# A change to a kernel

A Trainium2 kernel in raw Bass. Each change is traced through the code before it is run; then its result is given, and at the end why.

## The inputs

From the reference program:

~~~python
kernel_name = 'mk_gnn_resnorm_d4_gnn_r8_5e785b'
~~~

The reference program's inputs, by name, type and shape:

~~~text
x: float32 [1024, 512]
src: int32 [32768]
dst: int32 [32768]
L0_gnn_weight: float32 [512, 512]
L0_gnn_bias: float32 [512]
L1_gnn_W1: float32 [512, 512]
L1_gnn_b1: float32 [512]
L1_gnn_W2: float32 [512, 512]
L1_gnn_b2: float32 [512]
L1_gnn_W3: float32 [512, 512]
L1_gnn_b3: float32 [512]
L2_gnn_Wq: float32 [512, 512]
L2_gnn_bq: float32 [512]
L2_gnn_Wk: float32 [512, 512]
L2_gnn_bk: float32 [512]
L2_gnn_Wv: float32 [512, 512]
L2_gnn_bv: float32 [512]
L3_gnn_W1: float32 [512, 512]
L3_gnn_b1: float32 [512]
L3_gnn_W2: float32 [512, 512]
L3_gnn_b2: float32 [512]
~~~

## The kernel

This version passes the check below. Parts that the changes do not touch are left out, as marked.

~~~python
from contextlib import ExitStack
import concourse.bass as bass
from concourse import mybir
ALU = mybir.AluOpType
ACT = mybir.ActivationFunctionType
AX = mybir.AxisListType
F32 = mybir.dt.float32
F32R = mybir.dt.float32r
BF16 = mybir.dt.bfloat16
I32 = mybir.dt.int32
I16 = mybir.dt.int16
U16 = mybir.dt.uint16
P = 128
# ... lines 14 to 27 left out
HALF = 4
ZEROED = 5
def gnn_kernel(nc, x, src, dst, w0, b0, w1, b1, w2, b2, w3, b3, wq, bq, wk, bk, wv, bv, v1, c1, v2, c2, out):
    N, D = x.shape
    E = src.shape[0]
    NB = N // P
    FB = D // P
# ... lines 35 to 42 left out
    with ExitStack() as ctx:
        place = [(nc.sbuf_base + 63) // 64 * 64]
        def region(size):
            start = place[0]
            place[0] += (size + 31) // 32 * 32
            assert place[0] <= nc.sbuf_usable_end
            return start
        def at(name, start, shape, dt):
            return nc.alloc_sbuf_tensor_at(name, shape, dt, offset=start)
        def sb(name, shape, dt):
            size = {F32: 4, F32R: 4, I32: 4, BF16: 2, I16: 2, U16: 2}[dt]
            for n in shape[1:]:
                size *= n
            return at(name, region(size), shape, dt)
        def sem(name):
            return ctx.enter_context(nc.semaphore(name))
        W = D * FB * 4
        at_adj = region(NB * N * 4)
        adj = at("adj", at_adj, [P, NB, N], F32R)
# ... lines 62 to 70 left out
        r1 = region(4 * W)
# ... lines 72 to 76 left out
        v1_sb = at("v1_sb", r1, [P, FB, D], F32)
        v2_sb = at("v2_sb", r1 + W, [P, FB, D], F32)
        xt = at("xt", r1 + 2 * W, [P, FB, N], F32)
        y3_hi = at("y3_hi", r1 + 2 * W, [P, NB, D], F32R)
        r2 = region(4 * W)
# ... lines 82 to 92 left out
        gt3 = at("gt3", r2, [P, FB, N], F32)
# ... lines 94 to 98 left out
        tt_sums = at("tt_sums", r0, [P, 3, 2, D], F32)
        xt_sums = at("xt_sums", r1, [P, 3, 2, D], F32)
# ... lines 101 to 104 left out
        key_rows = at("key_rows", r3 + 2 * W + 8192, [G, 3, GE], F32)
        keyed = at("keyed", r3 + 2 * W, [P, CPG * G], F32)
        lo16 = at("lo16", r3 + 2 * W + 4096, [P, G, BY_DVE], I16)
        key16 = at("key16", r3 + 2 * W + 4608, [P, G, CPG], I16)
        apart = at("apart", r3 + 2 * W + 8192, [P, 3, CPG - BY_DVE, P], BF16)
        link = at("link", r3 + 2 * W, [P, NB, N], BF16)
        deg_row = at("deg_row", r3 + 2 * W, [1, N], F32)
        yb = (at("yb_hi", r3, [P, NB, D], F32R), at("yb_lo", r3 + 2 * W, [P, NB, D], F32R))
        rows_b = at("rows_b", r3 + 2 * W, [P, NB, D], F32)
        vv = at("vv", r3, [P, NB, D], F32)
        tt = at("tt", r3 + 2 * W, [P, FB, N], F32)
        rest_l3 = at("rest_l3", r3, [P, NB, N], F32R)
        r4 = region(W)
        wv_sb = at("wv_sb", r4, [P, FB, D], F32)
        hidden = at("hidden", r4, [P, 4, D], F32)
        probt = at("probt", r4, [P, 2, NB, P], F32)
        at_keys = region(2 * CPG * G * 4)
        edge_key = at("edge_key", at_keys, [P, 2, CPG * G], F32)
        grow = at("grow", at_keys, [2, D], F32)
        fold_rows = nc.dram_tensor("fold_rows", [2, D], F32, kind="Internal").ap()
        degrees_kept = nc.dram_tensor("degrees_kept", [1, N], F32, kind="Internal").ap()
        bias0 = sb("bias0", [P, D], F32)
        bias3 = sb("bias3", [P, D], F32)
# ... lines 128 to 136 stand in the diff
        ones2 = sb("ones2", [P, 2], F32R)
        col_lo = sb("col_lo", [P, P], I16)
        col_key = at("col_key", r3 + 2 * W + 14336, [P, KEYS, PAIR], I16)
        col_near = at("col_near", r3 + 2 * W + 15872, [P, P, BY_DVE], I16)
        span_at = sb("span_at", [P, ROUNDS], F32)
        bcol = sb("bcol", [P, 4, FB], F32)
        brow = sb("brow", [4 * FB, P], F32)
# ... lines 144 to 156 left out
        dinv = sb("dinv", [P, 2, NB], F32)
# ... lines 158 to 166 left out
        bank = ctx.enter_context(nc.psum_tensor("bank", [P, 8, 512], F32))
# ... lines 168 to 170 left out
        w_in = {k: sem("w_in_" + k) for k in ("q", "k", "2", "3", "1", "v", "v1", "v2")}
# ... lines 172 to 206 left out
        deg_set, dinv_set = sem("deg_set"), sem("dinv_set")
        hi_set, lo_set = sem("hi_set"), sem("lo_set")
        hs_done = sem("hs_done")
        act_out, dve_out = sem("act_out"), sem("dve_out")
        var_set, rstd_set = sem("var_set"), sem("rstd_set")
        normed = sem("normed")
        biased = sem("biased")
# ... lines 214 to 219 stand in the diff
        probs_set = sem("probs_set")
        probs_turned = sem("probs_turned")
        probt_set = sem("probt_set")
        mixed = sem("mixed")
        mixed_out = sem("mixed_out")
        stored = sem("stored")
        def each(kind, h=0):
# ... lines 227 to 231 left out
        along = {n: pair + xw_units(n, n + 1) for n, pair in enumerate(TURNS)}
# ... lines 233 to 236 left out
        upto = {kind: n + 1 for n, (kind, _, _) in enumerate(UNITS)}
        ORDER = []
        for n, (kind, _, _) in enumerate(UNITS):
            if kind in ("tb", "bw"):
                ORDER += [(m, k) for k in range(4) for m in (n, n + 1)]
            elif kind == "xw":
# ... lines 243 to 267 left out
        BEHIND = [m for m in range(ALONG, len(ORDER) - 4) if ORDER[m][0] <= UA]
        REST = [m for m in range(ALONG, len(ORDER) - 4) if ORDER[m][0] > UA]
        assert len(BEHIND) + len(REST) == len(ORDER) - 4 - ALONG and len(REST) >= 4
        def unit_bank(n):
            if n == NU - 1:
                return bank[:, HALF + 3, :]
            return bank[:, n % 4 + (HALF if n <= UA else 0), :]
# ... lines 275 to 281 stand in the diff
            return (act_out if who == "A" else dve_out), n
        TILES = [h * HALF + i for i in range(HALF) for h in range(2)]
        def tile_of(n):
            return TILES[n % NB] if n // NB == 2 else n % NB
        PARTS = [(of, n, m) for of in "tv" for m in ("M1", "M2") for n in range(2)]
        PARTS += [(of, n, m) for of in "tv" for m in ("M6", "M7", "M5", "M3", "M4") for n in range(2)]
# ... lines 288 to 293 stand in the diff
            who = "A" if part[2] == "M1" else "D"
            taken[who] += 2 if part[2] == "M5" else 1
# ... lines 296 to 310 stand in the diff
                    "S1": sums[:, 0], "S2": sums[:, 1], "S4": sums[:, 2]}
        LEFT = {"M1": "A11", "M2": "A12", "M3": "S4", "M4": "A22", "M5": "S1", "M6": "S2", "M7": "S3"}
        block = ctx.enter_context(nc.Block())
        def wview(w):
            return w.rearrange("(c p) n -> p c n", p=P)
        @block.sync
        def _(sp):
            sp.dma_start(edge_rows[:, 0, :], dst.rearrange("(g e) -> g e", e=GE)).then_inc(edges_in, 16)
            sp.dma_start(edge_rows[:, 1, :], src.rearrange("(g e) -> g e", e=GE)).then_inc(edges_in, 16)
            for h in range(2):
                sp.dma_start(xs[:, HALF * h:HALF * (h + 1), :],
                             x[h * D:(h + 1) * D, :].rearrange("(b p) d -> p b d", p=P)).then_inc(x_in[h], 16)
                if h == 0:
                    for k in range(FB):
                        sp.dma_start(w0_sb[:, k, :], w0[k * P:(k + 1) * P, :]).then_inc(w0_in[k], 16)
            sp.dma_start(wq_sb[:], wview(wq)).then_inc(w_in["q"], 16)
            sp.dma_start(wk_sb[:], wview(wk)).then_inc(w_in["k"], 16)
            for n, b in enumerate((bq, bk, b1, b2)):
                sp.dma_start(brow[n * FB:(n + 1) * FB, :], b.rearrange("(c p) -> c p", p=P)).then_inc(cols_in, 16)
            for t, b in ((bias0, b0), (bias3, b3), (biasv, bv), (biasc1, c1)):
                sp.dma_start(t[:], b.partition_broadcast(P)).then_inc(rows_in, 16)
            sp.dma_start(w1_sb[:], wview(w1)).then_inc(w_in["1"], 16)
            sp.wait_ge(unit_done, upto["wqT"])
            sp.dma_start(w2_sb[:], wview(w2)).then_inc(w_in["2"], 16)
            sp.wait_ge(unit_done, upto["wkT"])
            sp.dma_start(w3_sb[:], wview(w3)).then_inc(w_in["3"], 16)
            sp.dma_start(wv_sb[:], wview(wv)).then_inc(w_in["v"], 16)
            sp.wait_ge(unit_out, NU)
            sp.dma_start(fold_rows[:, :], grow[:]).then_inc(fold_kept, 16)
            sp.wait_ge(fold_kept, 16)
            for n, t in enumerate((fold1, fold2)):
                sp.dma_start(t[:], fold_rows[n, :].partition_broadcast(P)).then_inc(fold_in, 16)
            sp.wait_ge(row_out, 1)
            sp.dma_start(degrees_kept[:], deg_row[0:1, :]).then_inc(deg_kept, 16)
# ... lines 345 to 351 stand in the diff
            for j in range(NB - 1):
                sp.wait_ge(normed, 3 * NB + j + 1)
                sp.dma_start(out[j * P:(j + 1) * P, :], xs[:, j, :]).then_inc(stored, 16)
            for n, cols in enumerate((low_cols, high_cols)):
                sp.wait_ge(normed, 4 * NB + n)
                sp.dma_start(out[N - P:N, cols], xs[:, NB - 1, cols]).then_inc(stored, 16)
            sp.wait_ge(stored, 16 * (NB + 1))
        @block.gpsimd
        def _(pool):
            chain = [0]
            def then(ins):
                chain[0] += 1
                ins.then_inc(pool_set, 1)
                pool.wait_ge(pool_set, chain[0])
            then(nc.gpsimd.memset(ident[:], 0.0))
            then(nc.gpsimd.affine_select(out=ident[:], in_=ident[:], compare_op=ALU.not_equal, fill=1.0,
# ... lines 368 to 383 left out
            nc.gpsimd.tensor_tensor(bqb[:], bcol[:, 0, :], bcol[:, 1, :], ALU.mult).then_inc(bqb_set, 1)
            for h in range(NB):
# ... lines 386 to 390 left out
                nc.gpsimd.tensor_tensor(sym[:, h, own], sym[:, h, own].bitcast(F32), ident[:],
                                        ALU.add).then_inc(sym_set, 1)
            for h in range(NB):
                own = slice(h * P, (h + 1) * P)
                pool.wait_ge(adj_copied, h + 1)
                nc.gpsimd.tensor_tensor(adj[:, h, own], adj[:, h, own].bitcast(F32), ident[:],
                                        ALU.add).then_inc(adj_set, 1)
# ... lines 398 to 407 left out
            nc.gpsimd.tensor_tensor(dinv[:, 1, :], degs[:, 1, :], mhalf[:], ALU.pow).then_inc(dinv_set, 1)
            inverse_roots(HALF, NB)
            for j in range(NB):
                pool.wait_ge(lo_set, NB + j + 1)
                nc.gpsimd.tensor_tensor(xs[:, j, :], xs[:, j, :], bias3[:], ALU.add).then_inc(biased, 1)
            def left_sums(w, sums, done):
                h = D // 2
                then(nc.gpsimd.tensor_tensor(sums[:, 0], w[:, 0:2, h:D], w[:, 2:4, h:D], ALU.add))
                then(nc.gpsimd.tensor_tensor(sums[:, 1], sums[:, 0], w[:, 0:2, 0:h], ALU.subtract))
                nc.gpsimd.tensor_tensor(w[:, 0:2, h:D], w[:, 0:2, 0:h], w[:, 0:2, h:D], ALU.subtract)
                nc.gpsimd.tensor_tensor(sums[:, 2], w[:, 2:4, 0:h], sums[:, 1], ALU.subtract).then_inc(done, 1)
            pool.wait_ge(hs_done, HALF * 6)
            left_sums(mfold, m_sums, m_summed)
            pool.wait_ge(hs_done, HALF * 8)
            pool.wait_ge(w_in["v"], 16)
            left_sums(wv_sb, wv_sums, wv_summed)
            inverse_roots(NB, 2 * NB)
            def masks(m):
                if m >= 2:
                    pool.wait_ge(peak_set, m - 1)
                then(nc.gpsimd.tensor_scalar(mask[:, m % 2, :], count[:, TILES[m], 0:N], 1.0, None, ALU.min))
                nc.gpsimd.tensor_scalar(away[:, m % 2, :], mask[:, m % 2, :], -1.0, -NEG,
                                        ALU.add, ALU.mult).then_inc(masks_set, 1)
# ... lines 431 to 433 left out
            pool.wait_ge(hs_done, HALF * 12)
            pool.wait_ge(rows_in, 16 * 4)
            for m in range(NB):
                j = TILES[m]
                pool.wait_ge(rr_set, j + 1)
                nc.gpsimd.tensor_tensor(xs[:, j, :], xs[:, j, :], biasv[:], ALU.add).then_inc(mix_biased, 1)
            for m in range(2, 6):
                masks(m)
            inverse_roots(2 * NB, 2 * NB + 3)
            masks(6)
            masks(7)
            inverse_roots(2 * NB + 3, 3 * NB)
            pool.wait_ge(rows_in, 16 * 5)
            for m in range(NB):
# ... lines 448 to 453 stand in the diff
            def piece(m):
                n, k = ORDER[m]
                kind, f, h = UNITS[n]
                to = unit_bank(n)
                if k == 0 and n >= 4:
                    pe.wait_ge(unit_out, n - 3 if n < NU - 1 else UA + 1)
# ... lines 460 to 462 left out
                cols = slice(k * P, (k + 1) * P)
                rows = slice(f * P, (f + 1) * P)
                if kind == "xT":
                    pe.wait_ge(x_in[h], 16)
                    mm = pe.transpose(to[:, cols], xs[:, 4 * h + k, rows], ident[:])
                elif kind in ("wqT", "wkT", "w1T"):
                    w = {"wqT": wq_sb, "wkT": wk_sb, "w1T": w1_sb}[kind]
                    pe.wait_ge(w_in[kind[1]], 16)
                    mm = pe.transpose(to[:, cols], w[:, k, rows], ident[:])
                elif kind == "bT":
# ... lines 473 to 475 left out
                    mm = pe.transpose(to[:, 0:4 * FB], brow[:], ident[0:4 * FB, 0:4 * FB])
# ... lines 477 to 493 left out
                elif kind == "bw":
                    pe.wait_ge(w_in["2"], 16)
# ... lines 496 to 502 left out
                elif kind == "w12":
                    pe.wait_ge(w_in["2"], 16)
                    pe.wait_ge(unit_out, upto["w1T"])
                    mm = pe.matmul(to, w2_sb[:, k, rows], w1t[:, k, :], start=first, stop=last)
                elif kind == "wf":
                    pe.wait_ge(w_in["3"], 16)
# ... lines 509 to 566 left out
            def turn_links(h):
# ... lines 568 to 571 left out
                to = bank[:, HALF + h % 3, :].bitcast(BF16)
# ... lines 573 to 583 left out
            def rows_step(s, mat, y, lo_from, more=None, before={}):
                for k in range(NB):
# ... lines 586 to 590 left out
                    for b in range(HALF):
# ... lines 592 to 594 left out
                        to = bank[:, HALF * (s % 2) + b, :]
# ... lines 596 to 600 left out
                        if k == NB - 1:
                            mm.then_inc(hs_done, 1)
            def cols_part(s, ks, mat, y, lo_from, more, order):
                half = slice((s % 2) * D, (s % 2 + 1) * D)
                for n in ks:
                    k = order[n]
                    pe.wait_ge(lo_set, lo_from + n + 1)
                    for f in range(FB):
                        if n == 0:
                            bank_free(s, f)
                        to = bank[:, HALF * (s % 2) + f, :]
                        for m in [mat] + ([more] if more is not None else []):
                            for part in range(2):
                                mm = pe.matmul(to, y[part][:, k, f * P:(f + 1) * P], m[:, k, half],
                                               start=n == 0 and part == 0 and m is mat,
                                               stop=n == NB - 1 and part == 1 and (more is None or m is more))
                        if n == NB - 1:
                            mm.then_inc(hs_done, 1)
            def cols_steps(s, mat, y, lo_from, more=None, order=range(NB)):
                for ks in (range(HALF), range(HALF, NB)):
                    for half in range(2):
                        cols_part(s + half, ks, mat, y, lo_from, more, order)
            def part_taken(part):
                who, n = taken_at[part]
                pe.wait_ge(act_parts if who == "A" else dve_parts, n)
            def bank_free(s, b):
                if s == 0:
                    if b == 0:
                        pe.wait_ge(counted, 1)
                elif s == 1:
                    if b == 2:
# ... lines 632 to 643 stand in the diff
                    pe.wait_ge(*freed(s - 2, b))
            def by_cols(g):
                return lambda k, j: g[:, k, j * P:(j + 1) * P]
            def weight_step(s, half, g, w, g_from):
# ... lines 648 to 659 stand in the diff
            def degree_row(mat, first):
                for half in range(2):
                    for k in range(NB):
                        mm = pe.matmul(bank[0:2, first + half, :], ones2[:], mat[:, k, half * D:(half + 1) * D],
                                       start=k == 0, stop=k == NB - 1)
                mm.then_inc(row_summed, 1)
            def degree_cols(turn, to):
                pe.wait_ge(row_out, turn + 1)
                for j in range(NB):
                    mm = pe.matmul(bank[:, to, j:j + 1], deg_row[0:1, j * P:(j + 1) * P], ones[0:1, 0:1],
                                   start=True, stop=True)
                mm.then_inc(deg_summed, 1)
            def turn_step(s, half, norms):
                for f in range(FB):
                    bank_free(s, f)
                    for b in range(HALF):
                        j = HALF * half + b
                        pe.wait_ge(normed, norms + j + 1)
                        mm = pe.transpose(bank[:, HALF * (s % 2) + f, b * P:(b + 1) * P],
                                          xs[:, j, f * P:(f + 1) * P], ident[:])
                    mm.then_inc(hs_done, 1)
# ... lines 681 to 699 left out
            with pe.If(big > 0):
                pe.wait_ge(rest_set, 1)
                pe.wait_ge(*freed(0, 2))
# ... lines 703 to 706 left out
            def layer1(mats):
                more = mats[1] if len(mats) > 1 else None
                cols_steps(2, adj, yb, NB, more)
                for half in range(2):
                    weight_step(4 + half, half, lambda k, j: gt1[:, j, k, :], wfold, 2 + half)
                for s, y, lo_from in ((6, ya, 2 * NB), (8, yb, 3 * NB)):
                    for half in range(2):
                        rows_step(s + half, adj, y, lo_from, more)
            with pe.If(big < 1):
# ... lines 716 to 741 stand in the diff
                elif of == "s" and m == "M2":
# ... lines 743 to 749 stand in the diff
                            mm = pe.matmul(to[:, i * D // 2:(i + 1) * D // 2], b[:, k, rows], a[:, k, :],
                                           start=k == 0, stop=k == 1)
                else:
                    for k in range(2):
                        mm = pe.matmul(to, a[:, k, n * P:(n + 1) * P], b[:, k, :], start=k == 0, stop=k == 1)
                mm.then_inc(part_done, 1)
            def turn_probs(m):
                pe.wait_ge(probs_set, m + 1)
                if m == 0:
                    for part in PARTS[BEFORE_SCORES:BEFORE_SCORES + HALF]:
                        part_taken(part)
                else:
                    pe.wait_ge(probt_set, m)
                for j in range(NB):
                    mm = pe.transpose(bank[:, HALF + j // 4, (j % 4) * P:(j % 4 + 1) * P],
                                      score[:, m % 4, j * P:(j + 1) * P], ident[:])
                mm.then_inc(probs_turned, 1)
            def mix(m):
# ... lines 768 to 770 left out
                for j in range(NB):
                    mm = pe.matmul(bank[:, 6 + m % 2, :], probt[:, m % 2, j, :], vv[:, j, :],
# ... lines 773 to 775 left out
            for n in range(4):
                part(*PARTS[n])
            turn_step(11, 1, NB)
            for n in range(4, part_at["s", 1, "M4"]):
                part(*PARTS[n])
            turn_probs(0)
            for n in (2, 3):
                for m in ("M1", "M2", "M6"):
                    part("s", n, m)
# ... lines 785 to 787 left out
                part("s", n, "M7")
                part("s", n, "M5")
                turn_probs(2 * n - 2)
                mix(2 * n - 3)
                part("s", n, "M3")
                part("s", n, "M4")
                turn_probs(2 * n - 1)
            for m in range(4, NB):
                mix(m)
                if m < 6:
# ... lines 798 to 808 stand in the diff
                pe.wait_ge(rest_set, 2)
                layer3([adj, rest_l3])
        @block.scalar
        def _(act):
            def copy_unit(n):
                kind, f, h = UNITS[n]
                at_bank = unit_bank(n)
# ... lines 816 to 818 left out
                if kind == "xT":
                    ins = nc.scalar.copy(x0t[:, f, h * D:(h + 1) * D], at_bank)
                elif kind == "bT":
                    ins = nc.scalar.copy(bcol[:].rearrange("p n c -> p (n c)"), at_bank[:, 0:4 * FB])
                elif kind == "m":
                    ins = nc.scalar.mul(mfold[:, f, :], at_bank, SCALE)
                elif kind == "tb":
                    nc.scalar.mul(tb[:], at_bank[:, 0:FB], SCALE)
                    ins = nc.scalar.mul(c0[:, 0:FB], at_bank[:, FB:2 * FB], SCALE)
                elif kind == "u":
                    ins = nc.scalar.mul(urow[:], at_bank, SCALE)
                elif kind == "bw":
# ... lines 831 to 834 left out
                else:
                    to = {"wqT": wqt, "wkT": wkt, "xw": xw, "w1T": w1t, "w12": w12t,
# ... lines 837 to 855 left out
            nc.scalar.copy(edge_key[:, 0:2, :].rearrange("p a g -> p (a g)"), bank[:, 2, :]).then_inc(edge_set, 1)
# ... lines 857 to 887 left out
            def copy_adj(k):
                act.wait_ge(counted, 1)
                nc.scalar.copy(adj[:, k, :], count[:, k, 0:N]).then_inc(adj_copied, 1)
            def high0(k):
                act.wait_ge(dinv0_set, k + 1)
                nc.scalar.activation(ya[0][:, k, :], xw[:, k, :], ACT.Copy, scale=dinv[:, 0, k:k + 1]).then_inc(hi_set, 1)
# ... lines 894 to 909 left out
            def copy_cols(s, half, to, bias=None):
                for f in range(FB):
                    act.wait_ge(hs_done, s * HALF + f + 1)
                    at_bank = bank[:, HALF * (s % 2) + f, :]
                    to_f = to[:, f, half * D:(half + 1) * D]
                    if bias is None:
                        nc.scalar.copy(to_f, at_bank).then_inc(act_out, 1)
                    else:
                        nc.scalar.activation(to_f, at_bank, ACT.Identity, bias=bias[:, f:f + 1]).then_inc(act_out, 1)
            def high(y, k, of):
                nc.scalar.activation(y[0][:, k, :], of, ACT.Copy, scale=dinv[:, 1, k:k + 1]).then_inc(hi_set, 1)
# ... lines 921 to 924 left out
            for half in range(2):
                for f in range(FB):
                    act.wait_ge(hs_done, (2 + half) * HALF + f + 1)
                    nc.scalar.copy(gt1[:, half * HALF:(half + 1) * HALF, f, :],
                                   bank[:, HALF * half + f, :].rearrange("p (b c) -> p b c", c=P)).then_inc(act_out, 1)
            for s, y, rows in ((4, ya, rows_a), (6, yb, rows_b)):
                for k in range(NB):
                    act.wait_ge(*freed(s + k // HALF, k % HALF))
                    high(y, k, rows[:, k, :])
            def first_part(of, n):
                act.wait_ge(part_done, part_at[of, n, "M1"])
                if of == "s" and n >= 2:
                    act.wait_ge(probs_turned, 2 * n - 3)
                nc.scalar.copy(block_of(of, n, "C12"), as_rows(of, bank[:, bank_of((of, n, "M1")), :])).then_inc(act_parts, 1)
# ... lines 939 to 943 left out
            def copy_probs(m):
# ... lines 945 to 947 left out
                nc.scalar.copy(probt[:, m % 2, :, :].rearrange("p j q -> p (j q)"),
                               bank[:, HALF:HALF + 2, :].rearrange("p a b -> p (a b)")).then_inc(probt_set, 1)
# ... lines 950 to 957 left out
            first_part("v", 1)
            first_part("s", 0)
            first_part("s", 1)
            exponents(0)
            copy_probs(0)
            first_part("s", 2)
# ... lines 964 to 969 left out
            first_part("s", 3)
# ... lines 971 to 974 left out
                    copy_probs(5)
            copy_probs(6)
            for m in range(EAGER):
                high3(m)
            copy_probs(7)
            for m in range(EAGER, NB):
# ... lines 981 to 992 stand in the diff
            chain = [0]
            def then(ins):
                chain[0] += 1
                ins.then_inc(dve_set, 1)
                dve.wait_ge(dve_set, chain[0])
            then(V.memset(count[:, 0:ZEROED, :].bitcast(F32), 0.0))
# ... lines 999 to 1004 left out
            then(V.tensor_reduce(group_lim[:, 1, :], by_span, AX.X, ALU.max))
            for n in range(SPANS):
                of_span = slice(n * PAIR * P, (n + 1) * PAIR * P)
                ins = V.tensor_scalar(key_rows[:, 2, of_span], edge_rows[:, 0, of_span], group_lim[:, 0, n:n + 1], None,
                                      ALU.subtract)
            ins.then_inc(rows_set, 1)
            then(V.tensor_tensor(group_lim[:, 2, :], group_lim[:, 1, :], group_lim[:, 0, :], ALU.subtract))
            dve.wait_ge(const_set, 1)
            for n in range(2 * SPANS):
                ins = V.tensor_scalar(group_dia[:, n, :], ident[0:G, 0:G],
                                      group_lim[:, 2 * (n // SPANS), n % SPANS:n % SPANS + 1], None, ALU.mult)
# ... lines 1016 to 1019 left out
            V.tensor_tensor(keyed[:], bank[:, 3, 0:CPG * G], edge_key[:, 1, :], ALU.add).then_inc(win_added, 1)
# ... lines 1021 to 1023 left out
            V.tensor_copy(group_row[:].rearrange("p a g -> p (a g)"), bank[:, 0, 0:2 * SPANS * G]).then_inc(win_added, 1)
# ... lines 1025 to 1086 left out
            def low(n, y, of, scale):
                k = n % NB
                dve.wait_ge(hi_set, n + 1)
                V.scalar_tensor_tensor(out=y[1][:, k, :], in0=of, scalar=scale, in1=y[0][:, k, :].bitcast(F32),
                                       op0=ALU.mult, op1=ALU.subtract).then_inc(lo_set, 1)
            for h in range(NB):
                V.tensor_scalar(link[:, h, :], count[:, h, 0:N], 1.0, None, ALU.min).then_inc(link_set, 1)
# ... lines 1094 to 1106 left out
            for j in range(NB):
                V.tensor_tensor(xs[:, j, :], xs[:, j, :], bias0[:], ALU.add).then_inc(biased, 1)
            def moments(n):
# ... lines 1110 to 1112 left out
                V.tensor_scalar(veps[:, j:j + 1], mv[:, j, 1:2], EPS, None, ALU.add).then_inc(var_set, 1)
            def added(n, s, of_bias, scale):
                j, b = n % NB, n % HALF
                dve.wait_ge(hs_done, HALF * s + b + 1)
                dve.wait_ge(biased, of_bias)
                V.scalar_tensor_tensor(out=xs[:, j, :], in0=bank[:, HALF * (s % 2) + b, :],
                                       scalar=dinv[:, scale, j:j + 1], in1=xs[:, j, :],
                                       op0=ALU.mult, op1=ALU.add).then_inc(dve_out, 1)
            def residual(n, s, of_bias, scale):
                added(n, s, of_bias, scale)
                dve.wait_ge(*freed(s, n % HALF))
                moments(n)
            def normalise(n):
                j = tile_of(n)
                dve.wait_ge(rstd_set, n + 1)
                V.tensor_scalar(xs[:, j, :], xs[:, j, :], mv[:, j, 0:1], rstd[:, j:j + 1],
                                ALU.subtract, ALU.mult).then_inc(normed, 1)
            def make_rest(rest, turn):
                for h in range(NB):
                    own = slice(h * P, (h + 1) * P)
                    V.tensor_tensor(rest[:, h, :], count[:, h, 0:N], adj[:, h, :].bitcast(F32),
                                    ALU.subtract).then_inc(rest_part, 1)
                    dve.wait_ge(rest_part, turn * NB + h + 1)
                    ins = V.tensor_tensor(rest[:, h, own], rest[:, h, own].bitcast(F32), ident[:], ALU.add)
# ... lines 1137 to 1151 left out
            with dve.If(big > 0):
                dve.wait_ge(hs_done, 2 * HALF)
# ... lines 1154 to 1157 left out
                V.tensor_tensor(degs[:, 1, :], bank[:, 3, 0:NB], degs[:, 1, :], ALU.add).then_inc(deg_out, 1)
# ... lines 1159 to 1166 left out
            for j in range(HALF, NB):
                dve.wait_ge(*freed(1, j - HALF))
# ... lines 1169 to 1175 left out
            for n, y, rows, fold in ((0, ya, rows_a, fold2), (1, yb, rows_b, fold1)):
                for k in range(NB + 1):
                    if k < NB:
                        dve.wait_ge(hs_done, (4 + 2 * n) * HALF + k + 1)
                        V.scalar_tensor_tensor(out=rows[:, k, :], in0=bank[:, k, :],
                                               scalar=dinv[:, 1, k:k + 1], in1=fold[:],
                                               op0=ALU.mult, op1=ALU.add).then_inc(dve_out, 1)
# ... lines 1183 to 1191 left out
            def add_part(of, n, m, to, own, f=None):
                dve.wait_ge(part_done, part_at[of, n, m])
                at_bank = as_rows(of, bank[:, bank_of((of, n, m)), :])
                to, own = block_of(of, n, to), block_of(of, n, own)
                if f is not None and of == "t":
                    ins = V.scalar_tensor_tensor(out=to, in0=at_bank, scalar=tb[:, f + n:f + n + 1], in1=own,
                                                 op0=ALU.add, op1=ALU.add)
                else:
                    ins = V.tensor_tensor(to, at_bank, own, ALU.add)
                ins.then_inc(dve_parts, 1)
            def own_done(of, n, m, more=0):
                dve.wait_ge(dve_parts, taken_at[of, n, m][1] + more)
            def m2(of, n):
                who, count_ = taken_at[of, n, "M1"]
                dve.wait_ge(act_parts, count_)
                add_part(of, n, "M2", "C11", "C12", 0)
            def m6(of, n):
                add_part(of, n, "M6", "C12", "C12")
            def m7(of, n):
                if of == "s" and n >= 2:
                    dve.wait_ge(probs_turned, 2 * n - 2)
                own_done(of, n, "M6")
                add_part(of, n, "M7", "C21", "C12", 2)
            def m5(of, n):
                own_done(of, n, "M7")
                add_part(of, n, "M5", "C22", "C21")
                add_part(of, n, "M5", "C12", "C12")
            def m3(of, n):
                own_done(of, n, "M5")
                add_part(of, n, "M3", "C12", "C12", 0)
            def m4(of, n):
                add_part(of, n, "M4", "C21", "C21")
            def row_terms(first, last):
                for j in range(first, last):
# ... lines 1226 to 1228 left out
                    V.tensor_scalar(rr[:, j:j + 1], rr[:, j:j + 1], c0[:, FB:FB + 1], None, ALU.add).then_inc(rr_set, 1)
# ... lines 1230 to 1232 left out
            dve.wait_ge(*freed(11, 1))
            V.tensor_tensor(xt_sums[:, 0], xt[:, 0:2, D:N], xt[:, 0:2, 0:D], ALU.subtract).then_inc(xt_summed, 1)
            dve.wait_ge(*freed(11, 3))
            dve.wait_ge(xt_summed, 1)
            V.tensor_tensor(xt_sums[:, 1], xt[:, 2:4, D:N], xt_sums[:, 0], ALU.subtract).then_inc(xt_summed, 1)
            V.tensor_tensor(xt[:, 0:2, D:N], xt[:, 2:4, D:N], xt[:, 0:2, D:N], ALU.subtract).then_inc(xt_summed, 1)
            dve.wait_ge(xt_summed, 2)
            V.tensor_tensor(xt_sums[:, 2], xt[:, 2:4, 0:D], xt_sums[:, 1], ALU.subtract).then_inc(xt_summed, 1)
# ... lines 1241 to 1252 left out
            V.tensor_tensor(tt_sums[:, 2], tt[:, 2:4, 0:D], tt_sums[:, 1], ALU.subtract).then_inc(tt_summed, 1)
# ... lines 1254 to 1256 left out
            def mask_scores(m):
# ... lines 1258 to 1265 left out
                V.tensor_scalar(peak[:, 1, t:t + 1], peak[:, 0, t:t + 1], -1.0, None, ALU.mult).then_inc(peak_set, 1)
            def attended(m):
# ... lines 1268 to 1272 left out
                V.scalar_tensor_tensor(out=xs[:, t, :], in0=bank[:, 6 + m % 2, :], scalar=esum[:, 1, t:t + 1],
                                       in1=xs[:, t, :], op0=ALU.mult, op1=ALU.add).then_inc(mixed_out, 1)
                dve.wait_ge(mixed_out, m + 1)
                moments(2 * NB + m)
            def low3(m):
                t = TILES[m]
                dve.wait_ge(hi_set, 4 * NB + m + 1)
                V.scalar_tensor_tensor(out=y3[1][:, t, :], in0=xs[:, t, :], scalar=dinv[:, 1, t:t + 1],
                                       in1=y3[0][:, t, :].bitcast(F32), op0=ALU.mult, op1=ALU.subtract).then_inc(lo_set, 1)
# ... lines 1282 to 1291 left out
            for n in (2, 3):
# ... lines 1293 to 1299 left out
                m5("s", n)
                attended(2 * n - 3)
                normalise(2 * NB + 2 * n - 4)
                m3("s", n)
                mask_scores(2 * n)
                m4("s", n)
# ... lines 1306 to 1315 left out
            for m in (4, 5):
                low3(m)
            attended(7)
            normalise(2 * NB + 7)
            for m in (6, 7):
                low3(m)
# ... lines 1322 to 1352 stand in the diff
            V.tensor_scalar(veps[:, j:j + 1], mv[:, j, 1:2], EPS, None, ALU.add).then_inc(var_set, 1)
            dve.wait_ge(rstd_set, 4 * NB)
            for cols in (low_cols, high_cols):
                V.tensor_scalar(xs[:, j, cols], xs[:, j, cols], mv[:, j, 0:1], rstd[:, j:j + 1],
                                ALU.subtract, ALU.mult).then_inc(normed, 1)
_INS = ["x", "src", "dst", "L0_gnn_weight", "L0_gnn_bias", "L1_gnn_W1", "L1_gnn_b1", "L1_gnn_W2", "L1_gnn_b2",
# ... lines 1359 to 1374 left out
~~~

## The check

Each version is built for the chip and then run in the instruction-level simulator with its race detector on. The run must end, and the outputs must be finite and agree with the reference within bounds. A version can fail by a data race, a semaphore race, a deadlock, NaN or inf, wrong values, a read of memory that it has not written, or a refusal by the build. The simulator fills memory that was never written with NaN and refuses most reads of bytes that still belong to an earlier tile.

## Change 1, to the kernel above

~~~diff
--- before.py
+++ after.py
@@ -128,9 +128,13 @@
         biasv = sb("biasv", [P, D], F32)
         biasc1 = sb("biasc1", [P, D], F32)
         biasc2 = bias0
-        fold1 = sb("fold1", [P, D], F32)
-        fold2 = sb("fold2", [P, D], F32)
-        urow = sb("urow", [P, D], F32)
+        at_folds = region(3 * D * 4)
+        fold1 = at("fold1", at_folds, [P, D], F32)
+        fold2 = at("fold2", at_folds + D * 4, [P, D], F32)
+        urow = at("urow", at_folds + 2 * D * 4, [P, D], F32)
+        v1_sums = at("v1_sums", at_folds, [P, 3, 2, D // 2], F32)
+        wide = at("wide", r1 + 2 * W, [P, NB, D], F32)
+        gt_sums = at("gt_sums", r2 + 2 * W, [P, 3, 2, D], F32)
         ident = sb("ident", [P, P], F32)
         identb = sb("identb", [P, P], BF16)
         ones = sb("ones", [P, P], F32)
@@ -214,6 +218,7 @@
         masks_set = sem("masks_set")
         m_summed, wv_summed, xt_summed, tt_summed = sem("m_summed"), sem("wv_summed"), sem("xt_summed"), sem("tt_summed")
         part_done = sem("part_done")
+        v1_summed, gt_summed, hidden_set = sem("v1_summed"), sem("gt_summed"), sem("hidden_set")
         act_parts, dve_parts = sem("act_parts"), sem("dve_parts")
         rr_set, mix_biased = sem("rr_set"), sem("mix_biased")
         peak_set = sem("peak_set")
@@ -275,7 +280,7 @@
         EAGER = NB - 4
         low_cols, high_cols = slice(0, D // 2), slice(D // 2, D)
         y3 = (y3_hi, y3_lo)
-        WHO = "DD" "AA" "DD" "DD" "DD" "AA" "AA" "DD" "AA" "DD"
+        WHO = "DD" "AA" "DD" "DD" "DD" "AA" "AA" "AA" "DD"
         def freed(s, b):
             who = WHO[s]
             n = HALF * WHO[:s].count(who) + b + 1
@@ -288,6 +293,10 @@
         BEFORE_SCORES = len(PARTS)
         PARTS += [("s", n, m) for m in ("M1", "M2", "M6", "M7", "M5", "M3", "M4") for n in range(2)]
         PARTS += [("s", n, m) for n in (2, 3) for m in ("M1", "M2", "M6", "M7", "M5", "M3", "M4")]
+        IN_LAYER2 = len(PARTS)
+        PAIRS = [0, 1, 4, 5, 2, 3, 6, 7]
+        PARTS += [("h", n, m) for n in range(2) for m in ("M1", "M2")]
+        PARTS += [("h", n, m) for n in range(2) for m in ("M6", "M7", "M5", "M3", "M4")]
         part_at = {part: n + 1 for n, part in enumerate(PARTS)}
         taken_at, taken = {}, {"A": 0, "D": 0}
         for part in PARTS:
@@ -296,15 +305,18 @@
             taken_at[part] = who, taken[who]
         def bank_of(part):
             n = part_at[part] - 1
+            if part[0] == "h":
+                return (n - IN_LAYER2) % 8
             return n % 8 if n < BEFORE_SCORES + HALF else n % 4
         def as_rows(of, at_bank):
-            return at_bank.rearrange("p (i c) -> p i c", i=2) if of == "v" else at_bank
+            return at_bank.rearrange("p (i c) -> p i c", i=2) if of in "vh" else at_bank
         def block_of(of, n, name):
             h, w = int(name[2]) - 1, int(name[1]) - 1
             if of == "t":
                 return tt[:, 2 * w + n, h * D:(h + 1) * D]
-            if of == "v":
-                return vv[:, HALF * h + 2 * n:HALF * h + 2 * n + 2, w * D // 2:(w + 1) * D // 2]
+            if of in "vh":
+                to = vv if of == "v" else wide
+                return to[:, HALF * h + 2 * n:HALF * h + 2 * n + 2, w * D // 2:(w + 1) * D // 2]
             return score[:, 2 * (n % 2) + w, h * D:(h + 1) * D]
         def left_of(w, sums, h):
             return {"A11": w[:, 0:2, 0:h], "A12": w[:, 2:4, 0:h], "A22": w[:, 2:4, h:2 * h], "S3": w[:, 0:2, h:2 * h],
@@ -345,7 +357,7 @@
             sp.wait_ge(deg_kept, 16)
             sp.dma_start(degs[:, 1, :], degrees_kept[0, :].rearrange("(j p) -> p j", p=P),
                          allow_slow_non_contiguous=True).then_inc(deg_in, 16)
-            sp.wait_ge(part_done, len(PARTS))
+            sp.wait_ge(part_done, IN_LAYER2)
             sp.dma_start(v1_sb[:], wview(v1)).then_inc(w_in["v1"], 16)
             sp.dma_start(v2_sb[:], wview(v2)).then_inc(w_in["v2"], 16)
             sp.dma_start(biasc2[:], c2.partition_broadcast(P)).then_inc(rows_in, 16)
@@ -448,6 +460,8 @@
                 j = TILES[m]
                 pool.wait_ge(lo_set, 4 * NB + m + 1)
                 nc.gpsimd.tensor_tensor(xs[:, j, :], xs[:, j, :], biasc2[:], ALU.add).then_inc(biased, 1)
+            pool.wait_ge(w_in["v1"], 16)
+            left_sums(v1_sb, v1_sums, v1_summed)
             inverse_roots(3 * NB, 4 * NB)
         @block.tensor
         def _(pe):
@@ -632,12 +646,16 @@
                         pe.wait_ge(row_out, 1)
                 elif s == 12:
                     if b == 0:
-                        for part in PARTS[-HALF:]:
+                        for part in PARTS[IN_LAYER2 - HALF:IN_LAYER2]:
                             part_taken(part)
                 elif s == 13:
                     if b == 0:
                         pe.wait_ge(probt_set, NB)
                         pe.wait_ge(mixed_out, NB)
+                elif s == 14:
+                    part_taken(PARTS[IN_LAYER2 + 8 + b])
+                elif s == 15:
+                    part_taken(PARTS[IN_LAYER2 + (12 + b if b < 2 else 4 + b)])
                 else:
                     if s == 2 and b == 0:
                         pe.wait_ge(row_out, 1)
@@ -648,12 +666,12 @@
                 for b in range(HALF):
                     bank_free(s, b)
                     j = HALF * half + b
-                    for cols in (low_cols, high_cols) if (s, b) == (19, HALF - 1) else (slice(0, D),):
+                    for cols in (low_cols, high_cols) if (s, b) == (17, HALF - 1) else (slice(0, D),):
                         for k in range(FB):
                             if b == 0:
                                 pe.wait_ge(*freed(g_from, k))
                             if cols is high_cols:
-                                pe.wait_ge(*freed(18, 0))
+                                pe.wait_ge(*freed(16, 0))
                             mm = pe.matmul(bank[:, 0 if cols is high_cols else HALF * (s % 2) + b, cols],
                                            g(k, j), w[:, k, cols], start=k == 0, stop=k == FB - 1)
                         mm.then_inc(hs_done, 1)
@@ -716,26 +734,40 @@
                 layer1([adj])
             with pe.Else():
                 layer1([adj, rest_l1])
-            right = {"M1": xt[:, 0:2, 0:D], "M2": xt[:, 2:4, 0:D], "M3": xt[:, 2:4, D:N], "M7": xt[:, 0:2, D:N],
-                     "M5": xt_sums[:, 0], "M6": xt_sums[:, 1], "M4": xt_sums[:, 2]}
+            def right_of(w, sums):
+                return {"M1": w[:, 0:2, 0:D], "M2": w[:, 2:4, 0:D], "M3": w[:, 2:4, D:N], "M7": w[:, 0:2, D:N],
+                        "M5": sums[:, 0], "M6": sums[:, 1], "M4": sums[:, 2]}
+            right, right_h = right_of(xt, xt_sums), right_of(gt3, gt_sums)
             right_at = {"M5": 1, "M6": 2, "M7": 3, "M4": 4}
             lefts = {"t": left_of(mfold, m_sums, D // 2), "v": left_of(wv_sb, wv_sums, D // 2),
-                     "s": left_of(tt, tt_sums, D)}
+                     "s": left_of(tt, tt_sums, D), "h": left_of(v1_sb, v1_sums, D // 2)}
             def part(of, n, m):
                 at = part_at[of, n, m] - 1
                 to = bank[:, bank_of((of, n, m)), :]
-                a, b = lefts[of][LEFT[m]], right[m]
+                a, b = lefts[of][LEFT[m]], (right_h if of == "h" else right)[m]
                 if of == "t" and m == "M1" and n == 0:
                     pe.wait_ge(m_summed, 1)
                 if of == "v" and m == "M1" and n == 0:
                     pe.wait_ge(wv_summed, 1)
-                if at < HALF:
+                if of == "h":
+                    p = at - IN_LAYER2
+                    if p == 0:
+                        pe.wait_ge(v1_summed, 1)
+                    if p < HALF:
+                        pe.wait_ge(*freed(12, max(p, 1 if m == "M1" else 3)))
+                    elif p < 2 * HALF:
+                        pe.wait_ge(*freed(13, p - HALF))
+                    else:
+                        part_taken(PARTS[at - 8])
+                    if m in right_at:
+                        pe.wait_ge(gt_summed, right_at[m])
+                elif at < HALF:
                     pe.wait_ge(*freed(10, max(at, 1 if m == "M1" else 3)))
                 elif at < 2 * HALF:
                     pe.wait_ge(*freed(11, at - HALF))
                 else:
                     part_taken(PARTS[at - (8 if at < BEFORE_SCORES + 8 else HALF)])
-                if of != "s" and m in right_at:
+                if of in "tv" and m in right_at:
                     pe.wait_ge(xt_summed, right_at[m])
                 if of == "s" and m == "M1":
                     pe.wait_ge(dve_parts, taken_at["t", 1, "M2"][1])
@@ -743,7 +775,7 @@
                     pe.wait_ge(dve_parts, taken_at["t", 1, "M4"][1])
                 elif of == "s":
                     pe.wait_ge(tt_summed, 1)
-                if of == "v":
+                if of in "vh":
                     for i in range(2):
                         rows = slice((2 * n + i) * P, (2 * n + i + 1) * P)
                         for k in range(2):
@@ -798,11 +830,13 @@
                     turn_probs(m + 2)
             def layer3(mats):
                 more = mats[1] if len(mats) > 1 else None
-                for n, w in enumerate((v1_sb, v2_sb)):
-                    cols_steps(12 + 4 * n, adj, y3, (4 + n) * NB, more, TILES if n == 0 else range(NB))
-                    pe.wait_ge(w_in["v1" if n == 0 else "v2"], 16)
-                    for half in range(2):
-                        weight_step(14 + 4 * n + half, half, by_cols(gt3), w, 12 + 4 * n + half)
+                cols_steps(12, adj, y3, 4 * NB, more, TILES)
+                for n in range(IN_LAYER2, len(PARTS)):
+                    part(*PARTS[n])
+                cols_steps(14, adj, y3, 5 * NB, more, PAIRS)
+                pe.wait_ge(w_in["v2"], 16)
+                for half in range(2):
+                    weight_step(16 + half, half, by_cols(gt3), v2_sb, 14 + half)
             with pe.If(big < 1):
                 layer3([adj])
             with pe.Else():
@@ -981,12 +1015,15 @@
                 high3(m)
             copy_cols(12, 0, gt3)
             copy_cols(13, 1, gt3)
-            for k in range(NB):
-                act.wait_ge(*freed(14 + k // HALF, k % HALF))
-                nc.scalar.activation(y3[0][:, k, :], hidden[:, k % 4, :], ACT.Relu,
+            first_part("h", 0)
+            first_part("h", 1)
+            for m in range(NB):
+                k = PAIRS[m]
+                act.wait_ge(hidden_set, m + 1)
+                nc.scalar.activation(y3[0][:, k, :], hidden[:, m % 4, :], ACT.Relu,
                                      scale=dinv[:, 1, k:k + 1]).then_inc(hi_set, 1)
-            copy_cols(16, 0, gt3)
-            copy_cols(17, 1, gt3)
+            copy_cols(14, 0, gt3)
+            copy_cols(15, 1, gt3)
         @block.vector
         def _(dve):
             V = nc.vector
@@ -1322,31 +1359,54 @@
             with dve.If(big > 0):
                 dve.wait_ge(mixed, NB)
                 make_rest(rest_l3, 1)
-            def hidden_low(k):
-                dve.wait_ge(hi_set, 5 * NB + k + 1)
-                then(V.tensor_scalar(hidden[:, k % 4, :], hidden[:, k % 4, :], dinv[:, 1, k:k + 1], 0.0,
+            def hidden_at(m):
+                k = PAIRS[m]
+                own_done("h", k % HALF // 2, "M3" if k < HALF else "M4")
+                V.scalar_tensor_tensor(out=hidden[:, m % 4, :], in0=wide[:, k, :], scalar=dinv[:, 1, k:k + 1],
+                                       in1=biasc1[:], op0=ALU.mult, op1=ALU.add).then_inc(hidden_set, 1)
+            def hidden_low(m):
+                k = PAIRS[m]
+                dve.wait_ge(hi_set, 5 * NB + m + 1)
+                then(V.tensor_scalar(hidden[:, m % 4, :], hidden[:, m % 4, :], dinv[:, 1, k:k + 1], 0.0,
                                      ALU.mult, ALU.max))
-                V.tensor_tensor(y3[1][:, k, :], hidden[:, k % 4, :], y3[0][:, k, :].bitcast(F32),
+                V.tensor_tensor(y3[1][:, k, :], hidden[:, m % 4, :], y3[0][:, k, :].bitcast(F32),
                                 ALU.subtract).then_inc(lo_set, 1)
-            for k in range(NB):
-                dve.wait_ge(hs_done, 14 * HALF + k + 1)
-                V.scalar_tensor_tensor(out=hidden[:, k % 4, :], in0=bank[:, k, :], scalar=dinv[:, 1, k:k + 1],
-                                       in1=biasc1[:], op0=ALU.mult, op1=ALU.add).then_inc(dve_out, 1)
-                if k >= 1:
-                    hidden_low(k - 1)
-            hidden_low(NB - 1)
+            dve.wait_ge(*freed(13, 1))
+            V.tensor_tensor(gt_sums[:, 0], gt3[:, 0:2, D:N], gt3[:, 0:2, 0:D], ALU.subtract).then_inc(gt_summed, 1)
+            dve.wait_ge(*freed(13, 3))
+            dve.wait_ge(gt_summed, 1)
+            V.tensor_tensor(gt_sums[:, 1], gt3[:, 2:4, D:N], gt_sums[:, 0], ALU.subtract).then_inc(gt_summed, 1)
+            V.tensor_tensor(gt3[:, 0:2, D:N], gt3[:, 2:4, D:N], gt3[:, 0:2, D:N], ALU.subtract).then_inc(gt_summed, 1)
+            dve.wait_ge(gt_summed, 2)
+            V.tensor_tensor(gt_sums[:, 2], gt3[:, 2:4, 0:D], gt_sums[:, 1], ALU.subtract).then_inc(gt_summed, 1)
+            m2("h", 0)
+            m2("h", 1)
+            for n in range(2):
+                m6("h", n)
+                m7("h", n)
+                m5("h", n)
+                m3("h", n)
+                hidden_at(4 * n)
+                hidden_at(4 * n + 1)
+                hidden_low(4 * n)
+                m4("h", n)
+                hidden_at(4 * n + 2)
+                hidden_low(4 * n + 1)
+                hidden_at(4 * n + 3)
+                hidden_low(4 * n + 2)
+                hidden_low(4 * n + 3)
             for j in range(NB - 1):
-                residual(3 * NB + j, 18 + j // HALF, 3 * NB, 1)
+                residual(3 * NB + j, 16 + j // HALF, 3 * NB, 1)
                 if j >= 1:
                     normalise(3 * NB + j - 1)
             normalise(4 * NB - 2)
             j = NB - 1
             dve.wait_ge(biased, 3 * NB)
             for n, cols in enumerate((low_cols, high_cols)):
-                dve.wait_ge(hs_done, 20 * HALF + n)
+                dve.wait_ge(hs_done, 18 * HALF + n)
                 V.scalar_tensor_tensor(out=xs[:, j, cols], in0=bank[:, (NB - 1, 0)[n], cols], scalar=dinv[:, 1, j:j + 1],
                                        in1=xs[:, j, cols], op0=ALU.mult, op1=ALU.add).then_inc(dve_out, 1)
-                dve.wait_ge(dve_out, freed(19, HALF - 1)[1] + n)
+                dve.wait_ge(dve_out, freed(17, HALF - 1)[1] + n)
                 ins = V.bn_stats(stats2[:, n, :], xs[:, j, cols])
             then(ins)
             then(V.bn_aggr(mv[:, j, :], stats2[:].rearrange("p n s -> p (n s)")))
~~~

### Trace

1. The diff, in order.
- Folds: `fold1`, `fold2` and `urow` become views of `at_folds`, shared with `v1_sums`. `wide` sits at r1 + 2W and `gt_sums` at r2 + 2W.
- Semaphores `v1_summed`, `gt_summed` and `hidden_set` are added. `WHO` shrinks to 18 steps.
- `PARTS` gains 14 "h" parts, with `PAIRS`, `bank_of` and `block_of` extended to them.
- SP waits for `IN_LAYER2` instead of the whole list.
- Pool adds `left_sums(v1_sb, ...)`.
- PE gets new `bank_free` cases 14 and 15, `weight_step` constants 16 and 17, "h" matmuls, and a new `layer3`.
- ACT runs `first_part("h", ..)` and a `hidden_set` loop.
- DVE runs the `gt_sums`, m2..m4, `hidden_at` and `hidden_low`, with renumbered tails.

2. Sizes. With NB=8, D=512, FB=4, W is 8192 bytes. `v1_sums` is 3·2·256·4 = 6144, exactly 3·D·4. `gt_sums` is 12288, within 2W. `wide` is 16384 = 2W, over exactly the bytes of `y3_hi` and `xt`; `v1_sb` and `v2_sb` end at r1 + 2W. The folds were three separate D·4 regions before, so space does not grow.

3. Is `v1_sums` written while the folds are still read? Pool waits `w_in["v1"]`, which SP issues only after `part_done` reaches `IN_LAYER2`, in layer 2. The reads of `fold1` and `fold2` belong to layer 1's `V.scalar_tensor_tensor(... in1=fold[:])`, which DVE executes before its layer-2 work; `urow` is read in `row_terms`, ahead of `tt_summed`, which later "s" parts wait for. The layer-2 parts depend on that work, so this closes.

4. Step numbers. `freed(14, b)` counts A steps 2,3,10,11,12,13, giving 24+b+1, which matches the ACT copy order. `hs_done` reaches 64 after step 15. Step 17 gives 69, 70, 71, then low 72 and high 73. DVE waits `18 * HALF + n` = 72 and 73. These counts agree.

5. Banks for "h". The parts are p0 M1/0, p1 M2/0, p2 M1/1, p3 M2/1, p4..p8 M6,M7,M5,M3,M4 for n=0, and p9..p13 for n=1. Banks are p%8. p8 waits for p0's ACT copy and p13 waits for p5. Step 14 uses banks 0..3 and waits p8..p11. Step 15 uses banks 4..7 and waits p12, p13, p6, p7. Every last user is covered.

6. Operands of "h". p0 waits `freed(12, 1)`, so gt3 chunks 0 and 1 for nodes 0..511 are there. p1 waits `freed(12, 3)`. M5, M6, M7 and M4 wait `gt_summed` 1, 2, 3 and 4. M3 reads `gt3[:, 2:4, D:N]`; it is p7, which waits `freed(13, 3)`. The overwrite of `gt3[:, 0:2, D:N]` follows `gt_sums[:, 0]` through `gt_summed` 1. All are ordered.

7. Does `gt_sums` overwrite live `y3_lo`? The placement of `y3_lo` is in left-out lines. If it is r2 + 2W, `gt_sums[:, 0]` covers rows 0 and 1. The last trip at that time reads row `TILES[7]` = 7, and the second write waits `freed(13, 3)`. That would be clean as well.

8. Does `wide` overwrite live `y3_hi`? ACT's first write of C12 waits M1's `part_done`. The Trainium skill's tensor engine page states that matmuls start and complete in program order, so steps 12 and 13 have finished reading. This closes.

9. Which rows of `wide` does each block name? In `block_of`, h is `int(name[2]) - 1` and w is `int(name[1]) - 1`. Rows are 4h+2n and 4h+2n+1, columns w·256 onwards. For n=0: C11 is rows 0,1 low; C21 is rows 0,1 high; C12 is rows 4,5 low; C22 is rows 4,5 high.

10. When is each block final? m2 writes C11. m6 updates C12. m7 writes C21 = M7 + C12. m5 writes C22 and adds to C12. m3 finishes C12. m4 does `add_part(of, n, "M4", "C21", "C21")`. Rows 0 and 1 are complete only after M4, while rows 4 and 5 are complete after M3.

11. What does `hidden_at` wait for? `own_done("h", k % HALF // 2, "M3" if k < HALF else "M4")`. With m=0 and m=1, `PAIRS` gives k=0 and k=1, so it waits M3. In the DVE sequence, `m3("h", n)` is followed by `hidden_at(0)`, `hidden_at(1)`, `hidden_low(0)`, then `m4("h", n)`. Could rows 0 and 1 be complete anyway? No: their columns 256..511 lack M4. The score case differs because there w selects the tile, so C11 and C12 make tile 2n after M3. Here h selects the rows, so the same order does not carry over. Hidden rows 0, 1, and for n=1 rows 2, 3, are therefore formed from partial sums.

12. What happens to the bytes next? `hidden_at(1)` raises `hidden_set` to 2. ACT then runs the m=1 trip and writes `y3[0][:, 1, :]`, which is `y3_hi` row 1, the same bytes as `wide[:, 1, :]`. DVE's `hidden_low(0)` waits only `hi_set` 5·NB + 1, the m=0 write. It then goes to `m4("h", 0)`, which waits `part_done` for p8 and reads and writes `wide[:, 0:2, 256:512]`, row 1 included.

13. Does anything order ACT's row 1 write against m4? p8's `part_done` needs `act_parts` for p0 and `gt_summed` 4, neither of which follows ACT's m=1 activation. DVE waits `hi_set` 5·NB + 2 only in `hidden_low(1)`, after m4. ACT waits only `hidden_set` 2, given before m4. Nothing orders the two in either direction, so ACT's write and DVE's read and write of the same bytes race. For n=1 the same holds for row 3, with m=5.

14. Row 0 is ordered by `hidden_low(0)`, but m4 then adds M4 onto the rounded high half already in `y3_hi` row 0. PE step 14 reads it after `bank_free(14, 0)`, which waits for that M4 addition. So row 0 is also numerically wrong, in order.

15. m2, m6, m7, m5 and m3 need p1..p7, which need ACT copies of steps 12 and 13, the `gt_summed` values and, through p0, Pool's `v1_summed`. ACT does `first_part("h", 0)` and `("h", 1)` before its loop, needing p0 and p2. No cycle appears.

16. Ranking. The missing order between ACT's write of `y3_hi` row 1 and `m4("h", 0)` holds on every schedule and is met inside the run, before any output can be compared. The wrong sums in rows 0..3 are certain too, but show only at the comparison. The forecast is a data race on the bytes that `wide` and `y3_hi` share.

Verdict before the run: it fails with a data race (chance of passing: 3 in 100).

### Result

The version read memory that it had not written, or went out of bounds.

~~~text
RuntimeError: Attempt to read data for sbuf tensor wide_116 (id: 73) accessed memory that's potentially conflicting with
  - y3_hi_66 (line 51, 
~~~

## Trying a fix

Steps 10 to 14: `m4("h", 0)` reads `wide_116` (id 73) after ACT wrote `y3_hi_66`; the message is cut after "line 51,". `PAIRS` and `hidden_at` must take M3's rows 4, 5, 6, 7 first. `gt_sums` likely shares `y3_lo`'s bytes, so `hidden_low` must await every part.

~~~diff
--- before.py
+++ after.py
@@ -295,5 +295,5 @@
         PARTS += [("s", n, m) for n in (2, 3) for m in ("M1", "M2", "M6", "M7", "M5", "M3", "M4")]
         IN_LAYER2 = len(PARTS)
-        PAIRS = [0, 1, 4, 5, 2, 3, 6, 7]
+        PAIRS = [4, 5, 0, 1, 6, 7, 2, 3]
         PARTS += [("h", n, m) for n in range(2) for m in ("M1", "M2")]
         PARTS += [("h", n, m) for n in range(2) for m in ("M6", "M7", "M5", "M3", "M4")]
@@ -1362,9 +1362,10 @@
             def hidden_at(m):
                 k = PAIRS[m]
-                own_done("h", k % HALF // 2, "M3" if k < HALF else "M4")
+                own_done("h", k % HALF // 2, "M4" if k < HALF else "M3")
                 V.scalar_tensor_tensor(out=hidden[:, m % 4, :], in0=wide[:, k, :], scalar=dinv[:, 1, k:k + 1],
                                        in1=biasc1[:], op0=ALU.mult, op1=ALU.add).then_inc(hidden_set, 1)
             def hidden_low(m):
                 k = PAIRS[m]
+                dve.wait_ge(part_done, len(PARTS))
                 dve.wait_ge(hi_set, 5 * NB + m + 1)
                 then(V.tensor_scalar(hidden[:, m % 4, :], hidden[:, m % 4, :], dinv[:, 1, k:k + 1], 0.0,
~~~

Rows 4 and 5 leave `wide` after M3, and rows 0 and 1 only after M4, so no addition follows the ACT write. ACT, DVE and PE all follow `PAIRS`. The added wait keeps `y3_lo` writes behind the last read of `gt_sums`; p13 needs only p5 taken, which precedes `hidden_low(0)`, so no cycle forms. The unprinted place of `y3_lo` and other reused regions remain the risk, a modest one. Chance of passing: 82 in 100.

The patched version passed the check.

The run confirms the new row order and its waits in the simulator; the patched version was not run on a chip. The wait on `len(PARTS)` rests on a guess at left-out lines and adds more order than the reported fault needs: `hidden_low(0)` no longer overlaps the later parts. If `y3_lo` lies at r2 + 2W, a second fault needs that wait: the patched `hidden_low(0)` writes row 4 of `y3_lo`, over `gt_sums[:, 2]`, which p13 still has to read. This pass does not show whether the wait was needed. "p13 needs only p5 taken" omits `gt_summed` 4. Rows 4 to 7 do not all come "first": rows 0 and 1 precede 6 and 7.

## Why change 1 failed

The check's stated rule decides: most reads, through the old name, of bytes that now belong to another tensor are refused, even in order, and `m4`'s was one. Before the change DVE formed each hidden row from a complete bank, so no sum was finished in the bytes of `y3_hi`.

A chip would be harmed too: the values formed from rows 0 to 3 lack M4 in columns 256 to 511, and in rows 0 and 2 M4 lands on activations.

The trace in hindsight. The lines at fault were found, but the class was missed at steps 14 and 16. Step 14 says that "m4 then adds M4 onto the rounded high half already in `y3_hi` row 0", then calls row 0 only numerically wrong, and step 16 leaves that to the comparison. The stated check refuses most reads of bytes that belong to another tile, and `m4` reads `own` through the name `wide`. The `hi_set` wait in `hidden_low(0)` makes this certain, which should have ranked it first.

Step 16 instead ranked the row 1 race of step 13 first. The missing order there is real by the printed waits, but the message reports no race. The patched version lacks it: ACT writes only rows 4 and 5 of `y3_hi` before `m4("h", 0)` is done, and for n=1 it can write only rows 6 and 7 of the new group before `m4("h", 1)` is done. The missing M4 in rows 0 to 3, from step 11, is gone there too.

Step 7 looks only at `gt_sums` written over `y3_lo`. With the place that it supposes, the other direction fails: before the patch `hidden_low(0)` writes row 0 of `y3_lo`, over `gt_sums[:, 0]`, and no wait holds it behind p11, which reads those bytes.

To carry over. When a result buffer is reused in place under a second name, list which partial sums still touch each row before that row is handed over. In this check, most reads through the old name of bytes that the new name has already written are ownership refusals, even where no race exists.
